# A change to a kernel

A Trainium2 kernel in raw Bass. Each change is traced through the code before it is run; then its result is given, and at the end why.

## The inputs

From the reference program:

~~~python
kernel_name = 'mk_recurrent_d1_jaxref_r4_34a3f0'
~~~

The reference program's inputs, by name, type and shape:

~~~text
L0_attn_x: float32 [4, 2048, 256]
L0_attn_Wq: float32 [256, 256]
L0_attn_bq: float32 [256]
L0_attn_Wk: float32 [256, 256]
L0_attn_bk: float32 [256]
L0_attn_Wv: float32 [256, 256]
L0_attn_bv: float32 [256]
L0_attn_gamma: float32 [1]
L0_ffn_w_gate: float32 [704, 256]
L0_ffn_w_up: float32 [704, 256]
L0_ffn_w_down: float32 [256, 704]
~~~

## The kernel

This version passes the check below. Parts that the changes do not touch are left out, as marked.

~~~python
from contextlib import ExitStack
import concourse.bass as bass
from concourse import mybir
from concourse.alu_op_type import AluOpType as ALU
ACT = mybir.ActivationFunctionType
AX = mybir.AxisListType
F32 = mybir.dt.float32
F16 = mybir.dt.float16
BF16 = mybir.dt.bfloat16
P = 128
D = 256
I = 704
BATCHES = 4
TOKENS = 2048
ROWS = BATCHES * TOKENS
PAIRS = ROWS // (2 * P)
PB = TOKENS // (2 * P)
# ... lines 18 to 22 left out
KD = D // P
NCH = 2 * I // P
LOCH = NCH // 2
# ... lines 26 to 34 stand in the diff
BIG = 2.0 ** 22
CUT = 1.5 * BIG
XSCALE = 256.0
# ... lines 38 to 40 left out
def build(nc, x, Wq, bq, Wk, bk, Wv, bv, gamma, w_gate, w_up, w_down, out):
    xf = x.rearrange("b c d -> (b c) d").rearrange("(u p j) d -> u p (j d)", p=P, j=2)
    of = out.rearrange("b c d -> (b c) d").rearrange("(u p j) d -> u p (j d)", p=P, j=2)
    with ExitStack() as ctx:
        def sb(name, shape, dt=F32):
            return ctx.enter_context(nc.sbuf_tensor(name, shape, dt))
# ... lines 47 to 50 left out
        GU = ps("GU", [P, 2, 2, 512])
        TR = ps("TR", [P, 2, 1024], F16)
        DS = ps("DS", [P, 512])
        G = ps("G", [P, 512])
        id16 = sb("id16", [P, P], F16)
# ... lines 56 to 62 stand in the diff
        wdT = sb("wdT", [P, NCH + LOCH + 1, D], F16)
        wqkv = sb("wqkv", [P, 2, KD, D])
        wqT = sb("wqT", [P, KD, D])
        wkT = sb("wkT", [P, KD, D])
# ... lines 67 to 81 left out
        xnT = sb("xnT", [P, RING, 2, 4, P], F16)
# ... lines 83 to 100 left out
        xqT = sb("xqT", [P, 2, 2, 4, P], F16)
# ... lines 102 to 111 left out
        hs2 = sb("hs2", [P, 2, 2 * HB], F16)
        ht = sb("ht", [P, 6 * D])
        hT = sb("hT", [P, 6 * D])
        hg = sb("hg", [P, 6 * D], F16)
        hq = sb("hq", [P, 2, 2, 2 * I], F16)
        hqT = sb("hqT", [P, 2, NCH, P], F16)
# ... lines 118 to 123 stand in the diff
        nrm = sb("nrm", [P, 4])
        inv = sb("inv", [P, 4])
        tqrow = sb("tqrow", [1, D])
        wvk = sb("wvk", [P, KD, D + 2])
        raw = sb("raw", [P, KD, D])
# ... lines 129 to 137 left out
        unm = sb("unm", [P, 1])
        Mx = sb("Mx", [P, 2, KD, D], F16)
# ... lines 140 to 150 left out
        spare = gring[:, :, :, :].rearrange("p a b c -> p (a b c)")[:, GUR * D:2 * GRING * D]
        w_t, w_T, w_g = ((a, b_, a) for a, b_ in ((ht, h[:, 1, :]), (hT, spare),
                                                  (hg, hqT[:, :, :, :].rearrange("p a b c -> p (a b c)"))))
        wn = xnat[:, RING - 9:RING, :, :].rearrange("p a b c -> p (a b c)")
# ... lines 155 to 158 left out
        names = """consts ones table w_in0 w_in1 w_in2 small_w x_in0 x_in1 stats aggr var_m var_e rstd nb_d xs_done xhi
            xlo xamax xss_d xrr_d xs1_d xs2_d xt_d xT_d xw_d xg_d xhiq xloq x_tr x_ev gu_d sil_d h_d ham_d
# ... lines 161 to 167 stand in the diff
        def wait(eng, name, value):
            if not (isinstance(value, int) and value <= 0):
                eng.wait_ge(S[name], value)
# ... lines 171 to 173 left out
        def ring(t, u, n):
            if isinstance(u, int):
                return t[:, u % n]
            k = t[:, bass.ds(u % n, 1)]
            dims = "b c" if len(t.shape) == 4 else "b c d"
            return k.rearrange(f"p a {dims} -> p (a b) {dims[2:]}")
        def rows(t, u):
            if isinstance(u, int):
                return t[u]
            return t[bass.ds(u.with_bounds(min_val=0, max_val=PAIRS - 1), 1)].rearrange("o p n -> p (o n)")
# ... lines 184 to 190 left out
            return ap.rearrange("p (n e) -> p n e", e=2)
        def spread(ap, blks):
# ... lines 193 to 202 stand in the diff
            return eng.snap(r, min_val=low, max_val=high)
        def drive(eng, iteration):
            for p in range(-LEADT, PB + 4):
                iteration(p, p % 2, 0, p - PB + 3)
            with eng.Fori(1, BATCHES - 1) as b:
                for i in range(4, PB + 4):
# ... lines 209 to 216 stand in the diff
                return on | dict(h=h_at is not None, e=p - LAGE < PAIRS, o=True)
            if isinstance(p, int):
                has = lambda u: 0 <= u < PAIRS
                return dict(xf=has(p + LEADA + 1), xa=has(p + LEADA), xb=has(p + LEADB), xt=has(p + LEADT), m=has(p), mb=has(p - 1),
                            h=has(p - LAGH), e=has(p - LAGE), o=has(p - LAGE - 1))
            return dict.fromkeys(("xf", "xa", "xb", "xt", "m", "mb", "h", "e", "o"), True)
        def at_end(p):
# ... lines 224 to 231 stand in the diff
                out_.append((wraw[:, r0 * D:r1 * D], [paired(gun[q][:, r0 * D:r1 * D]) for q in range(2)], (r1 - r0) * XB))
            off = [0, 64]
# ... lines 234 to 237 left out
        def gate_up_copies(r):
            wview = wgu[:, :, :, :, :].rearrange("p q k m n -> p (q k) m n")
            tv = GU[:, r % 2, 0, :].rearrange("p (c n) -> p c n", c=4)
# ... lines 241 to 260 left out
        def _(sp):
# ... lines 262 to 286 left out
            def iteration(p, k, b=0, i=-1, tail=False, h_at=None):
                on = active(p, tail, h_at)
                if on["xf"]:
                    load_x(p + LEADA + 1, (k + LEADA + 1) % 2)
                if isinstance(p, int) and p == PAIRS - 1:
                    for name, value in (("xs_done", PAIRS), ("xlo", PAIRS), ("xt_d", PAIRS), ("xg_d", PAIRS)):
# ... lines 293 to 299 stand in the diff
                    wait(sp, "o_d", e + 1)
                    sp.dma_start(rows(of, e), end_row(p) if at_end(p) else o[:, 1 - k]).then_inc(S[f"out_d{1 - k}"], 16)
            drive(sp, iteration)
            sp.wait_ge(S["out_d0"], 8 * PAIRS)
            sp.wait_ge(S["out_d1"], 8 * PAIRS)
        @block.gpsimd
        def _(pool):
# ... lines 307 to 315 left out
            pool.wait_ge(S["ones"], 1)
# ... lines 317 to 331 left out
            def x_low(p, k):
                u, q = p + LEADA, (k + LEADA) % 2
                wait(pool, "xhi", u + 1)
                slot = ring(xnat, u, RING)
                g.tensor_tensor(slot[:, :, D:2 * D], xs[:, q], slot[:, :, 0:D], ALU.subtract).then_inc(S["xlo"], 1)
            def x_divide(p, k):
                u, q = p + LEADA, (k + LEADA) % 2
# ... lines 339 to 349 left out
            x_rstd(-2)
            w_divide(2)
# ... lines 352 to 357 stand in the diff
                    wait(pool, "gram_d", 2 * b + 2)
                if on["mb"]:
                    u, q = p - 1, (k + 1) % 2
                    wait(pool, "hrr_d", u + 1)
# ... lines 362 to 368 stand in the diff
                    x_low(p, k)
                    x_divide(p, k)
                if on["o"]:
                    e = p - LAGE - 1
                    wait(pool, "y_d", 2 * e + 2)
                    if at_end(p):
                        pool.wait_ge(S["xend_in"], 16 * ENDS)
                        g.tensor_tensor(end_row(p), y[:, 1 - k], end_row(p), ALU.add).then_inc(S["o_d"], 1)
                    else:
# ... lines 378 to 392 stand in the diff
        @block.scalar
        def _(act):
# ... lines 395 to 401 left out
            def gate_up_out(r):
                act.wait_ge(S["w_tr"], r + 1)
                for dst, src in gate_up_copies(r):
                    last = a.copy(dst, src)
                last.then_inc(S["w_ev"], 1)
            def attention_weights_out():
                for i, dst in enumerate((wqT, wkT)):
                    act.wait_ge(S["a_tr"], i + 1)
                    a.copy(dst[:, :, :], G[:, :].rearrange("p (k n) -> p k n", k=KD)).then_inc(S["a_ev"], 1)
                act.wait_ge(S["wvs_mm"], 1)
                a.copy(wvs[:, :], G[:, 0:D + 2]).then_inc(S["wvs_ev"], 1)
            def silu(p, j, c):
                n = 4 * p + 2 * j + c
                wait(act, "gu_d", n + 1)
                wait(act, "h_d", n - 1)
                if isinstance(n, int) and n == 0:
                    act.wait_ge(S["wkapd"], 1)
                a.activation(sil[:, c], GU[:, c, 0, 0:CH], ACT.Silu, scale=wkap[:, 0:1]).then_inc(S["sil_d"], 1)
            def hidden_out(p, j):
                n = 2 * (p - LAGH) + j
                wait(act, "down_d", n - 1)
                wait(act, "hA_tr", n + 1)
# ... lines 424 to 442 stand in the diff
                u = p + LEADB
                wait(act, "xt_d", u + 1)
# ... lines 445 to 450 left out
            def x_norm(p, k):
                u, q = p + LEADA, (k + LEADA) % 2
                wait(act, "nb_d", u + 1)
                wait(act, "xlo", u - 1)
# ... lines 455 to 463 left out
                a.copy(ring(xnat, u, RING)[:, :, 0:D], xs[:, q]).then_inc(S["xhi"], 1)
            act.wait_ge(S["consts"], 3)
            a.activation(sil[:, 0, 0:4], half[:, :], ACT.Silu).then_inc(S["table"], 1)
# ... lines 467 to 475 left out
            def down_out(p, j):
                for i, (n, c0, nc_) in down_slots(p, j):
                    act.wait_ge(S["w_tr"], GUR + i + 1)
                    a.copy(wdT[:, c0:c0 + nc_, n * P:(n + 1) * P],
                           TR[:, (i + j) % 2, 0:nc_ * P].rearrange("p (c m) -> p c m", m=P)).then_inc(S["w_ev"], 1)
            def iteration(p, k, b=0, i=-1, tail=False, h_at=None):
                on = active(p, tail, h_at)
                h_p = p if h_at is None else h_at
                if i == 3:
                    wait(act, "gram_d", 2 * b + 2)
                if on["xa"]:
                    x_norm(p, k)
                if on["m"]:
                    silu(p, 0, 0)
                down_out(p, 0)
                if on["h"]:
                    hidden_out(h_p, 0)
                if on["xb"]:
                    x_abs(p, k)
                if on["m"]:
                    silu(p, 0, 1)
# ... lines 497 to 503 stand in the diff
                    silu(p, 1, 0)
                down_out(p, 1)
                if on["h"]:
                    hidden_out(h_p, 1)
# ... lines 508 to 514 stand in the diff
        @block.vector
        def _(dve):
            v = nc.vector
            v.memset(ones32[:, :], 1.0).then_inc(S["ones"], 1)
            v.memset(lift[:, :], 0.0).then_inc(S["bpre"], 1)
            v.memset(Rx[:, :], 0.0).then_inc(S["bpre"], 1)
# ... lines 521 to 527 stand in the diff
            v.memset(lift[0:1, :], XSCALE).then_inc(S["bpre"], 1)
            v.memset(lift[32:33, :], XSCALE).then_inc(S["bpre"], 1)
            def x_front(p, k):
                u, q = p + LEADA, (k + LEADA) % 2
# ... lines 532 to 534 left out
            def x_var(p, part):
                u = p + LEADA
# ... lines 537 to 539 left out
                if part == 1:
# ... lines 541 to 543 left out
                    v.tensor_scalar(ve[:, :], mv[:, :, 1], EPS_LN, 1.0 / XSCALE ** 2, ALU.add, ALU.mult).then_inc(S["var_e"], 1)
            def x_scales(p, k, part):
                u, q = p + LEADA, (k + LEADA) % 2
                if part == 0:
                    wait(dve, "xs_done", u + 1)
                    v.tensor_reduce(xam[:, :], xs[:, q].rearrange("p j (b k) -> p (j b) k", b=XB), AX.X, ALU.max, apply_absolute_value=True).then_inc(S["xamax"], 1)
                if part == 1:
                    wait(dve, "xamax", u + 1)
                    v.tensor_scalar(xss[:, q], xam[:, :], TIE / 6.0, 1e-12 * XSCALE, ALU.mult, ALU.max).then_inc(S["xss_d"], 1)
# ... lines 553 to 560 left out
            def x_round(p, k, part):
                u, q = p + LEADB, (k + LEADB) % 2
                if part == 0:
                    wait(dve, "xT_d", u + 1)
                    v.scalar_tensor_tensor(xt[:, :], xT[:, :], CUT, xt[:, :], ALU.max, ALU.add).then_inc(S["xw_d"], 1)
# ... lines 566 to 575 left out
            def h_mul(p, k, j, c):
# ... lines 577 to 580 left out
                v.scalar_tensor_tensor(h[:, k, (2 * j + c) * CH:(2 * j + c + 1) * CH], GU[:, c, 1, 0:CH], wkap[:, 0:1],
                                       sil[:, c], ALU.mult, ALU.mult).then_inc(S["h_d"], 1)
            def h_scales(p, k, part):
                u, q = p, k
                if part == 0:
                    wait(dve, "h_d", 4 * u + 4)
# ... lines 587 to 594 left out
            def h_parts(p, k, part):
                u, q = p - 1, (k + 1) % 2
                if part == 0:
                    v.tensor_reduce(hmx[:, :], hss[:, :].rearrange("p (j b) -> p j b", j=2), AX.X, ALU.max).then_inc(S["hmx_d"], 1)
                if part == 1:
                    wait(dve, "hmx_d", u + 1)
                    v.reciprocal(hbe[:, :], hmx[:, :]).then_inc(S["hbe_d"], 1)
                    wait(dve, "g_d", 2 * (u - 1))
# ... lines 603 to 613 left out
            def h_round(p, k, part):
                u, q = p - 1, (k + 1) % 2
                if part == 0:
                    wait(dve, "hT_d", u + 1)
                    v.scalar_tensor_tensor(ht[:, 0:2 * I], hT[:, 0:2 * I], CUT, ht[:, 0:2 * I], ALU.max, ALU.add).then_inc(S["hw_d"], 1)
# ... lines 619 to 629 left out
            def e_mul(p, k, j, m_on):
                e = p - LAGE
                n = 2 * e + j
                wait(dve, "s_d", n + 1)
                wait(dve, "g_d", n + 1)
                if j == 0:
                    wait(dve, "o_d", e - 1)
                v.scalar_tensor_tensor(y[:, k, j * D:(j + 1) * D], s_bank(k, j, m_on), unm[:, 0:1],
                                       ring(gring, e, GRING)[:, j], ALU.mult, ALU.mult).then_inc(S["y_d"], 1)
            def answer(b, step):
                down = 1.0 / XSCALE ** 2
                if step in ("gram0", "gram1"):
                    m = int(step == "gram1")
                    wait(dve, "gram_d", 2 * b + m + 1)
                    v.tensor_scalar(HLs[:, m], G[:, D:2 * D], down, None, ALU.mult).then_inc(S["gram_e1"], 1)
                    wait(dve, "gram_e1", 2 * b + m + 1)
                    if m:
                        v.tensor_copy(As[:, 1, 0:P], HLs[:, 1, 0:P])
# ... lines 648 to 655 stand in the diff
                if step in ("t1q", "t1k"):
                    i, t1 = (0, t1q) if step == "t1q" else (1, t1k)
                    wait(dve, "t1_mm", 2 * b + i + 1)
                    for m in range(KD):
                        last = v.scalar_tensor_tensor(t1[:, m], bbc[:, i], scol[:, m:m + 1], G[:, m * D:(m + 1) * D],
                                                      ALU.mult, ALU.add)
                    last.then_inc(S["t1_ev"], 1)
                if step == "cols":
                    wait(dve, "col_mm", b + 1)
                    v.tensor_tensor(tcol[:, :], G[:, 0:4], bcolc[:, :], ALU.add).then_inc(S["tcol_d"], 1)
                    v.tensor_tensor(tqrow[:, :], G[0:1, D:2 * D], cbq[:, :], ALU.add).then_inc(S["row_ev"], 1)
                    wait(dve, "tcol_d", b + 1)
                    v.tensor_tensor(nrm[:, :], tcol[:, :], bcol[:, :], ALU.mult).then_inc(S["nrm1"], 1)
                if step == "norms":
                    wait(dve, "norm_mm", b + 1)
                    wait(dve, "nrm1", b + 1)
                    v.tensor_tensor(nrm[:, :], G[:, 0:4], nrm[:, :], ALU.add).then_inc(S["nrm2"], 1)
# ... lines 673 to 677 left out
                if step == "raw":
                    wait(dve, "raw_mm", b + 1)
                    v.tensor_copy(raw[:, :, :], G[:, :].rearrange("p (k n) -> p k n", k=KD)).then_inc(S["raw_ev"], 1)
                cs = css[:, :].rearrange("p (n c) -> p n c", c=2)
                if step == "tailor":
# ... lines 683 to 685 left out
                    v.tensor_copy(css[:, :], G[:, 0:4]).then_inc(S["cs_ev"], 1)
                    wait(dve, "cs_ev", b + 1)
                    v.scalar_tensor_tensor(den[:, :], tcol[:, 0:2], EPS_SUM, cs[:, :, 1], ALU.mult, ALU.add).then_inc(S["den1"], 1)
# ... lines 689 to 691 left out
                    v.tensor_scalar(den[:, :], den[:, :], float(D), None, ALU.add).then_inc(S["den3"], 1)
# ... lines 693 to 699 left out
                    for i in range(2):
                        v.scalar_tensor_tensor(mt[:, i, i * P:(i + 1) * P], wvs[:, i * P:(i + 1) * P], gt[:, i:i + 1], id32[:, :],
                                               ALU.mult, ALU.add).then_inc(S["tmp_d"], 1)
# ... lines 703 to 705 left out
                if step == "product":
# ... lines 707 to 710 left out
                    for i in range(2):
                        v.scalar_tensor_tensor(mt[:, i, 0:D], G[:, i * D:(i + 1) * D], gi[:, i:i + 1], mt[:, i, 0:D],
                                               ALU.mult, ALU.add).then_inc(S["mt_d"], 1)
                        v.scalar_tensor_tensor(mt[:, i, D:D + 1], cs[:, i, 0:1], gi[:, i:i + 1], rt[:, i:i + 1],
# ... lines 715 to 721 stand in the diff
                    wait(dve, "kap1", 2 * b + 2)
                    v.tensor_scalar(kap[:, :], kap[:, :], MTOP, None, ALU.mult).then_inc(S["kap_d"], 1)
                    wait(dve, "kap_d", b + 1)
                    wait(dve, "m_tr", b + 1)
                    gm = G[:, :].rearrange("p (k n) -> p k n", k=KD)
# ... lines 727 to 733 stand in the diff
                    v.scalar_tensor_tensor(Rx[32:33, :], G[0:1, 0:D], kap[0:1, 0:1], Rx[0:1, :], ALU.mult,
                                           ALU.subtract).then_inc(S["mats"], 1)
            def w_scales(z):
# ... lines 737 to 739 left out
                v.tensor_reduce(wam[:, own], src.rearrange("p (b k) -> p b k", k=BLK),
                                AX.X, ALU.max, apply_absolute_value=True).then_inc(S["wamax"], 1)
# ... lines 742 to 745 left out
            def w_largest():
                for m, own in enumerate((slice(0, GUR * XB), slice(192, 192 + 4 * CB))):
                    v.tensor_reduce(wmax[:, m:m + 1], wam[:, own], AX.X, ALU.max).then_inc(S["wmaxd"], 1)
            def w_parts():
# ... lines 750 to 752 left out
                v.tensor_scalar(wkap[:, 0:1], wbeta[:, 0:1], 1.0 / (XSCALE * TIE * TIE), None, ALU.mult).then_inc(S["wkapd"], 1)
# ... lines 754 to 764 left out
            def w_round(z):
# ... lines 766 to 768 left out
                v.scalar_tensor_tensor(w_t[z][:, 0:n], w_T[z][:, 0:n], CUT, w_t[z][:, 0:n], ALU.max, ALU.add).then_inc(S["wwd"], 1)
# ... lines 770 to 825 left out
            dve.wait_ge(S["bpre"], 8)
# ... lines 827 to 838 stand in the diff
                if on["xa"]:
                    x_scales(p, k, 0)
                if on["xf"]:
                    wait(dve, "stats", 2 * (p + LEADA + 1) + 2)
# ... lines 843 to 850 left out
                attention(0, 1)
# ... lines 852 to 857 left out
                if on["mb"]:
# ... lines 859 to 866 stand in the diff
                    h_parts(p, k, 4)
# ... lines 868 to 871 left out
                if on["mb"]:
# ... lines 873 to 878 stand in the diff
                    h_round(p, k, 1)
                attention(1, 0)
# ... lines 881 to 884 left out
                attention(1, 1)
                if on["mb"]:
# ... lines 887 to 894 stand in the diff
                    h_scales(p, k, 2)
            drive(dve, iteration)
        @block.tensor
# ... lines 898 to 904 stand in the diff
                if i:
                    pe.wait_ge(S["a_ev"], i)
                for k in range(KD):
                    for n in range(KD):
                        last = t.transpose(G[:, k * D + n * P:k * D + (n + 1) * P], wqkv[:, i, n, k * P:(k + 1) * P], id32[:, :])
                last.then_inc(S["a_tr"], 1)
            pe.wait_ge(S["a_ev"], 2)
            for m in range(KD):
                last = t.matmul(G[:, 0:D + 2], ones32[:, :], wvx[:, m], start=(m == 0), stop=(m == KD - 1))
# ... lines 914 to 929 left out
            def down_transposes(p, j):
                for i, (n, c0, nc_) in down_slots(p, j):
# ... lines 932 to 934 left out
                    pe.wait_ge(S["x_ev"], 2 * (p + LEADT) + j)
# ... lines 936 to 939 left out
            def hidden_transposes(p, k, j, c, x_on):
# ... lines 941 to 946 left out
                if (j, c) == (0, 0):
                    if isinstance(u, int) and u == 0:
                        pe.wait_ge(S["x_ev"], 2 * (LAGH + LEADT) - 1)
                    else:
                        wait(pe, "hB_ev", 2 * u)
                if (j, c) == (0, 1):
                    if isinstance(u, int) and u + LAGH + LEADT > PAIRS:
                        wait(pe, "hA_ev", 2 * u)
                    else:
                        wait(pe, "x_ev", 2 * (u + LAGH + LEADT))
                if (j, c) == (1, 0):
                    wait(pe, "hB_ev", 2 * u + 1)
                if (j, c) == (1, 1):
                    if x_on:
                        wait(pe, "x_ev", 2 * (u + LAGH + LEADT) + 1)
# ... lines 962 to 967 left out
            def row_transposes(p, k, j, h_on):
                u, q = p + LEADT, (k + LEADT) % 2
                if j == 0:
                    wait(pe, "xhiq", u + 1)
                    wait(pe, "xloq", u + 1)
                    wait(pe, "xlo", u + 1)
                wait(pe, "x_ev", 2 * u - 1 + j)
                if h_on:
                    wait(pe, "hA_ev", 2 * (p - LAGH) + 1 + j)
# ... lines 977 to 980 left out
                slot = ring(xnat, u, RING)
                for z in range(4):
                    t.transpose(TR[:, j, z * P:(z + 1) * P], xq[:, q, j, z // 2, z % 2 * P:(z % 2 + 1) * P], id16[:, :])
                for z in range(4):
                    last = t.transpose(TR[:, j, (4 + z) * P:(5 + z) * P], slot[:, j, z * P:(z + 1) * P], id16[:, :])
                last.then_inc(S["x_tr"], 1)
            def gate_up(p, k, j, c):
                n = 4 * p + 2 * j + c
                if c == 0:
                    wait(pe, "x_ev", 2 * p + 1 + j)
                wait(pe, "h_d", n - 1)
                terms = [(0, 0), (1, 0), (1, 1)]
                for i, (a_, b_) in enumerate(terms):
                    for kc in range(KD):
                        for m in range(2):
# ... lines 996 to 1060 stand in the diff
                    for k in range(KD):
                        for c in range(KD):
                            from_ = As if (k, c) == (1, 0) else HLs
                            last = t.transpose(G[:, k * D + c * P:k * D + (c + 1) * P], from_[:, c, k * P:(k + 1) * P], id32[:, :])
                    last.then_inc(S["lh_tr"], 1)
                if step in ("t1q", "t1k"):
                    wT = wqT if step == "t1q" else wkT
                    wait(pe, "G_ev", b + 1)
                    if step == "t1k":
                        wait(pe, "t1_ev", 2 * b + 1)
                    for m in range(KD):
                        for k in range(KD):
                            last = t.matmul(G[:, m * D:(m + 1) * D], Gs[:, k, m * P:(m + 1) * P], wT[:, k],
                                            start=(k == 0), stop=(k == KD - 1))
# ... lines 1075 to 1080 stand in the diff
                                t.matmul(G[:, 2 * i + n:2 * i + n + 1], wT[:, k, n * P:(n + 1) * P], scol[:, k:k + 1],
                                         start=(k == 0), stop=(k == KD - 1))
                    for k in range(KD):
                        last = t.matmul(G[0:1, D:2 * D], scol[:, k:k + 1], wqT[:, k], start=(k == 0), stop=(k == KD - 1))
                    last.then_inc(S["col_mm"], 1)
                if step == "norms":
                    wait(pe, "raw_ev", b + 1)
                    wait(pe, "prod_d", 2 * b + 2)
                    for i in range(2):
                        for n in range(KD):
                            last = t.matmul(G[:, 2 * i + n:2 * i + n + 1], prod[:, i, 0, n * P:(n + 1) * P], ones32[:, 0:1],
                                            start=True, stop=True)
                    last.then_inc(S["norm_mm"], 1)
                if step == "raw":
                    wait(pe, "t1_ev", 2 * b + 2)
                    for m in range(KD):
                        for k in range(KD):
                            t.matmul(G[:, m * D:(m + 1) * D], wkT[:, k, m * P:(m + 1) * P], t1q[:, k], start=(k == 0), stop=False)
                        last = t.matmul(G[:, m * D:(m + 1) * D], brow[:, 1, m * P:(m + 1) * P], tqrow[:, :], start=False, stop=True)
                    last.then_inc(S["raw_mm"], 1)
                if step == "tailor":
                    wait(pe, "nrm2", b + 1)
                    wait(pe, "wvk_d", b + 1)
                    for i in range(KD):
                        for m in range(KD):
                            last = t.matmul(G[:, 2 * i:2 * i + 2], raw[:, m, i * P:(i + 1) * P], wvk[:, m, D:D + 2],
                                            start=(m == 0), stop=(m == KD - 1))
                    last.then_inc(S["cs_mm"], 1)
                if step == "product":
                    wait(pe, "cs_ev", b + 1)
                    for i in range(KD):
                        for m in range(KD):
# ... lines 1113 to 1125 stand in the diff
                    last.then_inc(S["r_tr"], 1)
            def iteration(p, k, b=0, i=-1, tail=False, h_at=None):
# ... lines 1128 to 1139 stand in the diff
                        hidden_transposes(h_p, k, j, 1, on["xt"])
                    attention(j, 0)
                    if on["m"]:
                        gate_up(p, k, j, 1)
                    if on["xt"]:
# ... lines 1145 to 1153 stand in the diff
        "L0_attn_gamma", "L0_ffn_w_gate", "L0_ffn_w_up", "L0_ffn_w_down"]
_OUT = (4, 2048, 256)
# ... lines 1156 to 1169 left out
~~~

## The check

Each version is built for the chip and then run in the instruction-level simulator with its race detector on. The run must end, and the outputs must be finite and agree with the reference within bounds. A version can fail by a data race, a semaphore race, a deadlock, NaN or inf, wrong values, a read of memory that it has not written, or a refusal by the build. The simulator fills memory that was never written with NaN and refuses most reads of bytes that still belong to an earlier tile.

## Change 1, to the kernel above

~~~diff
--- before.py
+++ after.py
@@ -26,9 +26,9 @@
 GUR = 2 * I // P
 R0 = (GUR + 1) // 2
 RING = 12
-GRING = 8
+GRING = 10
 ENDS = PB - 1
-LEADA, LEADB, LEADT, LAGH, LAGE = 3, 2, 1, 2, PB
+LEADA, LEADB, LEADT, LAGH, LAGE = 3, 2, 1, 2, PB + 2
 EPS_LN = 1e-5
 EPS_SUM = 1e-6
 TIE = 1.0 + 2.0 ** -22
@@ -56,7 +56,6 @@
         id32 = sb("id32", [P, P])
         ones32 = sb("ones32", [P, P])
         perm16 = sb("perm16", [P, P], F16)
-        one16 = sb("one16", [P, 2], F16)
         lift = sb("lift", [P, P], F16)
         half = sb("half", [P, 4])
         wgu = sb("wgu", [P, 2, KD, 4, CH], F16)
@@ -118,6 +117,8 @@
         HLs = sb("HLs", [P, KD, D])
         As = sb("As", [P, KD, D])
         Gs = sb("Gs", [P, KD, D])
+        xsum = sb("xsum", [P, 2, 2 * PB])
+        ssum = sb("ssum", [P, 2])
         scol = sb("scol", [P, 2])
         t1q, t1k, prod = HLs, As, wqkv
         tcol = sb("tcol", [P, 4])
@@ -161,7 +162,7 @@
             hss_d hrr_d hmx_d hbe_d hsp_d hs1_d hs2_d hun_d ht_d hT_d hw_d hg_d hhiq hloq hA_tr hB_tr hA_ev
             hB_ev down_d g_d s_d y_d o_d xe_in0 xe_in1 xend_in out_d0 out_d1 wamax wmaxd walld wbet wkapd wssd wrrd
             ws1d ws2d wtd wTd wwd wgd whid wlod dupd w_tr w_ev wd_ev a_tr a_ev wvs_mm wvs_ev bpre gram_d
-            gram_e1 gram_e2 sum_mm sum_ev lh_tr G_ev t1_mm t1_ev prod1 prod_d col_mm norm_mm tcol_d
+            gram_e1 gram_e2 sum_rd sum_ev lh_tr G_ev t1_mm t1_ev prod1 prod_d col_mm norm_mm tcol_d
             nrm1 nrm2 row_ev inv_d wvk_d raw_mm raw_ev cs_mm cs_ev pm_mm den1 den2 den3 den4 gt_d gi_d rt_d
             tmp_d mt_d mtop_d mall_d kap1 kap_d m_tr r_tr mhi_d rhi_d mats""".split()
         S = {n: sem(n) for n in names}
@@ -193,10 +194,20 @@
             return ap.rearrange("p (n o e) -> p n o e", o=1, e=2).broadcast_to([P, blks // 2, BLK, 2])
         def spread_in_order(ap, blks):
             return ap.rearrange("p (n e o) -> p n e o", o=1, e=2).broadcast_to([P, blks // 2, 2, BLK])
-        STEPS = {(0, 0, 0): "sums", (0, 0, 1): "gram0", (0, 1, 0): "gram1", (0, 1, 1): "cols",
-                 (1, 0, 0): "turn", (1, 0, 1): "t1q", (1, 1, 0): "t1k", (1, 1, 1): "raw",
-                 (2, 0, 0): "norms", (2, 0, 1): "weigh", (2, 1, 0): "tailor", (2, 1, 1): "product",
-                 (3, 0, 0): "high_low", (3, 0, 1): "row"}
+        ASKS = {(-1, 1, 2): "gram0_first", (0, 0, 1): "gram0_last", (1, 0, 1): "gram1", (2, 0, 1): "cols",
+                (2, 1, 0): "turn", (2, 1, 2): "t1q", (3, 0, 1): "t1k", (3, 1, 1): "raw", (4, 0, 0): "norms",
+                (4, 0, 2): "tailor", (4, 1, 0): "product", (5, 0, 0): "high_low", (5, 0, 1): "row"}
+        ANSWERS = {(0, 1, 0): "gram0", (1, 1, 0): "gram1", (2, 0, 0): "sums", (2, 1, 0): "cols", (2, 1, 1): "turn",
+                   (3, 0, 0): "t1q", (3, 1, 0): "t1k", (4, 0, 0): "raw", (4, 0, 1): "norms", (4, 0, 2): "weigh",
+                   (4, 1, 0): "tailor", (4, 1, 1): "product", (5, 0, 0): "high_low", (5, 0, 1): "row"}
+        ASKS_END = {(-1, 1, 2): "gram0_first", (0, 0, 1): "gram0_last", (1, 0, 1): "gram1", (2, 0, 1): "cols",
+                    (2, 1, 0): "turn", (2, 1, 1): "t1q", (2, 1, 2): "t1k", (3, 0, 0): "raw", (3, 0, 1): "norms",
+                    (3, 0, 2): "tailor", (3, 1, 1): "product", (4, 1, 2): "high_low_row"}
+        ANSWERS_END = {(0, 1, 0): "gram0", (1, 1, 0): "gram1", (2, 0, 0): "sums", (2, 1, 0): "cols", (2, 1, 1): "turn",
+                       (2, 1, 2): "t1q", (3, 0, 0): "t1k", (3, 0, 1): "raw", (3, 0, 2): "norms", (3, 1, 0): "weigh",
+                       (3, 1, 1): "tailor", (3, 1, 2): "product", (4, 1, 2): "high_low_row"}
+        def at_step(table, table_end, b, at):
+            return (table_end if isinstance(b, int) and b == BATCHES - 1 else table).get(at)
         def own_value(eng, value, low, high):
             r = eng.alloc_register()
             eng.reg_add(r, value, 0)
@@ -209,8 +220,8 @@
                     iteration(b * PB + i, i % 2, b, i - PB + 3)
             for p in range(3 * PB + 4, PAIRS + 1):
                 iteration(p, p % 2, BATCHES - 1, p - 4 * PB + 3)
-            for p in range(PAIRS + 1, PAIRS + PB + 1):
-                iteration(p, p % 2, tail=True, h_at=PAIRS + 1 if p == PAIRS + 3 else None)
+            for p in range(PAIRS + 1, PAIRS + LAGE + 1):
+                iteration(p, p % 2, BATCHES - 1, p - 4 * PB + 3, tail=True, h_at=p if p == PAIRS + 1 else None)
         def active(p, tail, h_at):
             if tail:
                 on = dict.fromkeys(("xf", "xa", "xb", "xt", "m", "mb"), False)
@@ -224,8 +235,11 @@
             return isinstance(p, int) and p - LAGE - 1 >= PAIRS - ENDS
         def end_row(p):
             return xend[p - (LAGE + 1) - (PAIRS - ENDS)]
+        def pending(p):
+            before = active(p - 1, False, None)
+            return before["e"] and before["m"]
         def s_bank(k, j, m_on):
-            return G[:, 0:D] if m_on else GU[:, j, k, 0:D]
+            return DS[:, D:2 * D] if m_on else GU[:, j, k, 0:D]
         def w_units():
             out_ = []
             for r0, r1 in ((0, R0), (R0, GUR)):
@@ -293,7 +307,7 @@
                         sp.wait_ge(S[name], value)
                     for z in range(ENDS):
                         sp.dma_start(xend[z], rows(xf, PAIRS - ENDS + z)).then_inc(S["xend_in"], 16)
-                if on["e"] and not tail and not (isinstance(p, int) and p - LAGE >= PAIRS - ENDS):
+                if on["e"] and not (isinstance(p, int) and p - LAGE >= PAIRS - ENDS):
                     sp.dma_start(xe[:, k], rows(xf, p - LAGE)).then_inc(S[f"xe_in{k}"], 16)
                 if on["o"]:
                     e = p - LAGE - 1
@@ -352,6 +366,12 @@
             x_low(-2, 0)
             x_divide(-2, 0)
             x_rstd(-1)
+            def norm_products(b):
+                for z, (t1, wT) in enumerate(((t1q, wqT), (t1k, wkT))):
+                    wait(pool, "t1_ev", 2 * b + z + 1)
+                    g.tensor_tensor(prod[:, z], t1[:, :, :], wT[:, :, :], ALU.mult).then_inc(S["prod1"], 1)
+                    wait(pool, "prod1", 2 * b + z + 1)
+                    g.tensor_tensor(prod[:, z, 0], prod[:, z, 0], prod[:, z, 1], ALU.add).then_inc(S["prod_d"], 1)
             def iteration(p, k, b=0, i=-1, tail=False, h_at=None):
                 on = active(p, tail, h_at)
                 if i == 3:
@@ -362,7 +382,10 @@
                     wait(pool, "hg_d", u)
                     g.tensor_tensor(paired(ht[:, 0:2 * I]), paired(h[:, q]), spread(hrr[:, q], 4 * CB),
                                     ALU.mult).then_inc(S["ht_d"], 1)
-                if i == 2:
+                last_batch = isinstance(b, int) and b == BATCHES - 1
+                if last_batch and i == 3:
+                    norm_products(b)
+                if i == (3 if last_batch else 4):
                     wait(pool, "nrm2", b + 1)
                     g.tensor_tensor(inv[:, :], nrm[:, :], half[:, :], ALU.pow).then_inc(S["inv_d"], 1)
                 if on["xa"]:
@@ -378,15 +401,11 @@
                         wait(pool, f"xe_in{1 - k}", 8 * (e - (1 - k)) + 16)
                         wait(pool, f"out_d{1 - k}", 8 * (e - (1 - k)))
                         g.tensor_tensor(o[:, 1 - k], y[:, 1 - k], xe[:, 1 - k], ALU.add).then_inc(S["o_d"], 1)
-                if i == 1:
-                    for z, (t1, wT) in enumerate(((t1q, wqT), (t1k, wkT))):
-                        wait(pool, "t1_ev", 2 * b + z + 1)
-                        g.tensor_tensor(prod[:, z], t1[:, :, :], wT[:, :, :], ALU.mult).then_inc(S["prod1"], 1)
-                        wait(pool, "prod1", 2 * b + z + 1)
-                        g.tensor_tensor(prod[:, z, 0], prod[:, z, 0], prod[:, z, 1], ALU.add).then_inc(S["prod_d"], 1)
+                if i == 3 and not last_batch:
+                    norm_products(b)
                 if on["xf"]:
                     x_rstd(p + 1)
-                if i == 2:
+                if i == (3 if last_batch else 4):
                     wait_apart(pool, "mtop_d", b + 1)
                     g.partition_all_reduce(mall[:, :], mtop[:, :], P, bass.bass_isa.ReduceOp.max).then_inc(S["mall_d"], 1)
             drive(pool, iteration)
@@ -424,19 +443,26 @@
                 a.copy(hqT[:, j, 0:6], TR[:, j, 0:6 * P].rearrange("p (c m) -> p c m", m=P)).then_inc(S["hA_ev"], 1)
                 wait(act, "hB_tr", n + 1)
                 a.copy(hqT[:, j, 6:NCH], TR[:, 1 - j, 0:5 * P].rearrange("p (c m) -> p c m", m=P)).then_inc(S["hB_ev"], 1)
-            def rows_out(p, k, j, e_on):
+            def rows_out(p, k, j, e_on, b, i):
                 u, q = p + LEADT, (k + LEADT) % 2
+                at = (i + PB - 2) % PB * 2
+                if i == 2 and j == 0:
+                    wait(act, "sum_ev", b + 1)
                 wait(act, "x_tr", 2 * u + j + 1)
                 wait(act, "gu_d", 4 * (u - 1))
                 if e_on:
                     wait(act, "s_d", 2 * (p - LAGE))
                 a.copy(xqT[:, q, j], TR[:, j, 0:512].rearrange("p (c m) -> p c m", m=P))
-                a.copy(ring(xnT, u, RING)[:, j], TR[:, j, 512:1024].rearrange("p (c m) -> p c m", m=P)).then_inc(S["x_ev"], 1)
+                rows_ = ring(xnT, u, RING)[:, j].rearrange("p (z m) t -> p z m t", m=KD)
+                from_ = TR[:, j, 512:1024].rearrange("p (z m t) -> p z m t", z=2, m=KD)
+                for m in range(KD):
+                    last = a.activation(rows_[:, :, m], from_[:, :, m], ACT.Copy, accum_out=xsum[:, m, at + j:at + j + 1])
+                last.then_inc(S["x_ev"], 1)
             def g_out(p, k, j, e_on):
                 u = p - LAGH
                 wait(act, "down_d", 2 * u + j + 1)
                 if e_on:
-                    wait(act, "y_d", 2 * (p - LAGE))
+                    wait(act, "y_d", 2 * (p - LAGE - 1))
                 a.activation(ring(gring, u, GRING)[:, j], DS[:, 0:D], ACT.Silu,
                              scale=hun[:, (k - LAGH) % 2, j:j + 1]).then_inc(S["g_d"], 1)
             def x_abs(p, k):
@@ -497,7 +523,7 @@
                 if on["mb"]:
                     h_abs(p)
                 if on["xt"]:
-                    rows_out(p, k, 0, on["e"])
+                    rows_out(p, k, 0, on["e"], b, i)
                 if on["h"]:
                     g_out(h_p, k, 0, on["e"])
                 if on["m"]:
@@ -508,7 +534,7 @@
                 if on["m"]:
                     silu(p, 1, 1)
                 if on["xt"]:
-                    rows_out(p, k, 1, on["e"])
+                    rows_out(p, k, 1, on["e"], b, i)
                 if on["h"]:
                     g_out(h_p, k, 1, on["e"])
             drive(act, iteration)
@@ -521,7 +547,6 @@
             v.memset(wvx[:, :, D + 1:D + 2], 1.0).then_inc(S["bpre"], 1)
             for n in range(2):
                 v.memset(dn[1][n][:, 0:64], 0.0).then_inc(S["dupd"], 1)
-            v.memset(one16[:, :], 1.0).then_inc(S["ones"], 1)
             dve.wait_ge(S["consts"], 4)
             v.tensor_copy(paired_in_order(perm16[:, :]), in_order(id16[:, :])).then_inc(S["ones"], 1)
             dve.wait_ge(S["bpre"], 3)
@@ -648,8 +673,10 @@
                     v.scalar_tensor_tensor(As[:, m, m * P:D], G[:, m * P:D], down, HLs[:, m, m * P:D],
                                            ALU.mult, ALU.add).then_inc(S["gram_e2"], 1)
                 if step == "sums":
-                    wait(dve, "sum_mm", b + 1)
-                    v.tensor_scalar(scol[:, :], G[:, 0:2], 1.0 / XSCALE, None, ALU.mult).then_inc(S["sum_ev"], 1)
+                    wait(dve, "x_ev", 2 * (b + 1) * PB)
+                    v.tensor_reduce(ssum[:, :], xsum[:, :, :], AX.X, ALU.add).then_inc(S["sum_rd"], 1)
+                    wait(dve, "sum_rd", b + 1)
+                    v.tensor_scalar(scol[:, :], ssum[:, :], 1.0 / XSCALE, None, ALU.mult).then_inc(S["sum_ev"], 1)
                 if step == "turn":
                     wait(dve, "lh_tr", b + 1)
                     v.tensor_tensor(Gs[:, :, :], G[:, :].rearrange("p (k n) -> p k n", k=KD), As[:, :, :], ALU.add).then_inc(S["G_ev"], 1)
@@ -715,7 +742,7 @@
                                                ALU.mult, ALU.add).then_inc(S["mt_d"], 1)
                     wait(dve, "mt_d", 4 * b + 4)
                     v.tensor_reduce(mtop[:, :], mt[:, :, :], AX.XY, ALU.max, apply_absolute_value=True).then_inc(S["mtop_d"], 1)
-                if step == "high_low":
+                if step in ("high_low", "high_low_row"):
                     wait(dve, "mall_d", b + 1)
                     v.tensor_scalar(unm[:, :], mall[:, :], 1.0 / (MTOP * XSCALE), None, ALU.mult).then_inc(S["kap1"], 1)
                     v.reciprocal(kap[:, :], mall[:, :]).then_inc(S["kap1"], 1)
@@ -727,7 +754,7 @@
                     v.tensor_scalar(Mx[:, 0], gm, kap[:, 0:1], None, ALU.mult).then_inc(S["mhi_d"], 1)
                     wait(dve, "mhi_d", b + 1)
                     v.scalar_tensor_tensor(Mx[:, 1], gm, kap[:, 0:1], Mx[:, 0], ALU.mult, ALU.subtract).then_inc(S["mats"], 1)
-                if step == "row":
+                if step in ("row", "high_low_row"):
                     wait(dve, "r_tr", b + 1)
                     v.tensor_scalar(Rx[0:1, :], G[0:1, 0:D], kap[0:1, 0:1], None, ALU.mult).then_inc(S["rhi_d"], 1)
                     wait(dve, "rhi_d", b + 1)
@@ -827,12 +854,15 @@
             def iteration(p, k, b=0, i=-1, tail=False, h_at=None):
                 on = active(p, tail, h_at)
                 def attention(j, c):
-                    if (i, j, c) in STEPS:
-                        if STEPS[(i, j, c)] == "high_low":
-                            wait(dve, "y_d", 2 * (p - LAGE))
-                        answer(b, STEPS[(i, j, c)])
+                    step = at_step(ANSWERS, ANSWERS_END, b, (i, j, c))
+                    if step in ("high_low", "high_low_row"):
+                        wait(dve, "y_d", 2 * b * PB)
+                    if step:
+                        answer(b, step)
                 if on["m"]:
                     h_mul(p, k, 0, 0)
+                if not tail and pending(p):
+                    e_mul(p - 1, 1 - k, 1, True)
                 attention(0, 0)
                 if on["xf"]:
                     x_front(p + 1, 1 - k)
@@ -859,8 +889,9 @@
                     h_parts(p, k, 3)
                 if on["xf"]:
                     x_var(p + 1, 1)
-                if on["e"]:
-                    e_mul(p, k, 0, on["m"])
+                if on["e"] and not on["m"]:
+                    e_mul(p, k, 0, False)
+                attention(0, 2)
                 if on["xb"]:
                     x_round(p, k, 0)
                 if on["mb"]:
@@ -873,6 +904,8 @@
                     h_round(p, k, 0)
                 if on["m"]:
                     h_mul(p, k, 1, 0)
+                if on["e"] and on["m"]:
+                    e_mul(p, k, 0, True)
                 if on["xb"]:
                     x_round(p, k, 2)
                 if on["mb"]:
@@ -887,8 +920,8 @@
                     h_round(p, k, 3)
                 if on["m"]:
                     h_scales(p, k, 0)
-                if on["e"]:
-                    e_mul(p, k, 1, on["m"])
+                if on["e"] and not on["m"]:
+                    e_mul(p, k, 1, False)
                 attention(1, 2)
                 if on["m"]:
                     h_scales(p, k, 1)
@@ -898,7 +931,7 @@
         def _(pe):
             t = nc.tensor
             pe.wait_ge(S["consts"], 5)
-            pe.wait_ge(S["ones"], 3)
+            pe.wait_ge(S["ones"], 2)
             pe.wait_ge(S["small_w"], 16 * (8 + 3 * KD))
             pe.wait_ge(S["bpre"], 3)
             for i in range(2):
@@ -996,65 +1029,51 @@
                             last = t.matmul(GU[:, c, m, 0:CH], xqT[:, k, j, 2 * a_ + kc], wgu[:, b_, kc, 2 * m + c],
                                             start=(i == 0 and kc == 0), stop=(i == 2 and kc == KD - 1))
                 last.then_inc(S["gu_d"], 1)
-            def down_product(p, k, j):
+            def down_product(p, k, j, m_on):
                 n = 2 * (p - LAGH) + j
                 wait(pe, "hA_ev", n + 1)
                 wait(pe, "hB_ev", n + 1)
                 wait(pe, "g_d", n)
+                wait(pe, "y_d", 2 * (min(p, PAIRS) if isinstance(p, int) else p) - 2 * LAGE + (j if m_on else 0))
                 for z in range(NCH):
                     t.matmul(DS[:, 0:D], hqT[:, j, z], wdT[:, z], start=(z == 0), stop=False)
                 for z in range(LOCH + 1):
                     last = t.matmul(DS[:, 0:D], hqT[:, j, LOCH + z], wdT[:, NCH + z], start=False, stop=(z == LOCH))
                 last.then_inc(S["down_d"], 1)
-            def s_product(p, k, j, b, last_step, m_on):
+            def s_product(p, k, j, b, first, m_on):
                 e = p - LAGE
                 n = 2 * e + j
                 bank = s_bank(k, j, m_on)
-                if m_on or (isinstance(p, int) and p == PAIRS):
-                    wait(pe, "y_d", n)
+                if m_on:
+                    wait(pe, "g_d", 2 * (p - LAGH) + j + 1)
+                elif p == PAIRS:
+                    pe.wait_ge(S["h_d"], 4 * PAIRS)
                 else:
                     wait(pe, "y_d", n - 3)
-                if isinstance(p, int) and p == PAIRS and j == 0:
-                    pe.wait_ge(S["h_d"], 4 * PAIRS)
-                if last_step:
-                    wait(pe, *answered(b, last_step))
+                if first:
+                    wait(pe, "mats", 2 * b + 2)
                 slot = ring(xnT, e, RING)
                 for i, (a_, b_) in enumerate(((1, 0), (0, 0), (0, 1))):
                     for kc in range(KD):
                         t.matmul(bank, slot[:, j, 2 * a_ + kc], Mx[:, b_, kc], start=(i == 0 and kc == 0), stop=False)
                 t.matmul(bank, lift[:, :], Rx[:, :], start=False, stop=True).then_inc(S["s_d"], 1)
-            def answered(b, step):
-                return {"gram0": ("gram_e2", 2 * b + 1), "gram1": ("gram_e2", 2 * b + 2), "sums": ("sum_ev", b + 1),
-                        "turn": ("G_ev", b + 1), "t1q": ("t1_ev", 2 * b + 1), "t1k": ("t1_ev", 2 * b + 2),
-                        "cols": ("nrm1", b + 1), "norms": ("nrm2", b + 1), "weigh": ("nrm2", b + 1),
-                        "raw": ("raw_ev", b + 1), "tailor": ("cs_ev", b + 1),
-                        "product": ("mt_d", 4 * b + 4), "high_low": ("mats", 2 * b + 1), "row": ("mats", 2 * b + 2)}[step]
             def tile(first, n):
                 return ring(xnat, first + n // 2, RING)[:, n % 2]
             def ask(b, step):
                 tiles = TOKENS // P
-                if step in ("sums", "gram0", "gram1"):
+                if step in ("gram0_first", "gram0_last", "gram1"):
                     first = b * PB if isinstance(b, int) else own_value(pe, b * PB, PB, (BATCHES - 2) * PB)
-                if step in ("gram0", "gram1"):
                     m = int(step == "gram1")
-                    wait(pe, "xlo", (b + 1) * PB)
-                    wait(pe, "xhi", (b + 1) * PB)
-                    wait(pe, *(("gram_e2", 2 * b + 1) if m else ("sum_ev", b + 1)))
-                    for n in range(tiles):
+                    n0, n1 = {"gram0_first": (0, PB), "gram0_last": (PB, tiles), "gram1": (0, tiles)}[step]
+                    wait(pe, "xlo", b * PB + n1 // 2)
+                    wait(pe, "xhi", b * PB + n1 // 2)
+                    wait(pe, *(("gram_e2", 2 * b + 1) if m else ("mats", 2 * b)))
+                    for n in range(n0, n1):
                         x_ = tile(first, n)
                         last = t.matmul(G[:, m * P:2 * D], x_[:, m * P:(m + 1) * P], x_[:, m * P:2 * D],
                                         start=(n == 0), stop=(n == tiles - 1))
-                    last.then_inc(S["gram_d"], 1)
-                if step == "sums":
-                    wait(pe, "xlo", (b + 1) * PB)
-                    wait(pe, "xhi", (b + 1) * PB)
-                    for m in range(KD):
-                        for n in range(tiles):
-                            x_ = tile(first, n)
-                            for z in range(2):
-                                last = t.matmul(G[:, m:m + 1], x_[:, z * D + m * P:z * D + (m + 1) * P], one16[:, 0:1],
-                                                start=(n == 0 and z == 0), stop=(n == tiles - 1 and z == 1))
-                    last.then_inc(S["sum_mm"], 1)
+                    if n1 == tiles:
+                        last.then_inc(S["gram_d"], 1)
                 if step == "turn":
                     wait(pe, "nrm1", b + 1)
                     wait(pe, "row_ev", b + 1)
@@ -1075,6 +1094,7 @@
                     last.then_inc(S["t1_mm"], 1)
                 if step == "cols":
                     wait(pe, "gram_e2", 2 * b + 2)
+                    wait(pe, "sum_ev", b + 1)
                     for i, wT in enumerate((wqT, wkT)):
                         for n in range(KD):
                             for k in range(KD):
@@ -1113,13 +1133,13 @@
                             last = t.matmul(G[:, i * D:(i + 1) * D], raw[:, m, i * P:(i + 1) * P], wvk[:, m, 0:D],
                                             start=(m == 0), stop=(m == KD - 1))
                     last.then_inc(S["pm_mm"], 1)
-                if step == "high_low":
+                if step in ("high_low", "high_low_row"):
                     wait(pe, "mt_d", 4 * b + 4)
                     for k in range(KD):
                         for i in range(KD):
                             last = t.transpose(G[:, k * D + i * P:k * D + (i + 1) * P], mt[:, i, k * P:(k + 1) * P], id32[:, :])
                     last.then_inc(S["m_tr"], 1)
-                if step == "row":
+                if step in ("row", "high_low_row"):
                     wait(pe, "mats", 2 * b + 1)
                     for i in range(KD):
                         last = t.transpose(G[0:1, i * P:(i + 1) * P], mt[:, i, D:D + 1], id32[:, :])
@@ -1128,12 +1148,16 @@
                 on = active(p, tail, h_at)
                 h_p = p if h_at is None else h_at
                 def attention(j, c):
-                    if (i, j, c) in STEPS:
-                        wait(pe, "y_d", 2 * (p - LAGE) + j + c // 2)
-                        ask(b, STEPS[(i, j, c)])
+                    step = at_step(ASKS, ASKS_END, b, (i, j, c))
+                    if step:
+                        ask(b, step)
                 for j in range(2):
                     if on["m"]:
                         gate_up(p, k, j, 0)
+                    if j == 0 and not tail and pending(p):
+                        s_product(p - 1, 1 - k, 1, b, False, True)
+                    if j == 1 and on["e"] and on["m"]:
+                        s_product(p, k, 0, b, i == 5, True)
                     down_transposes(p, j)
                     if on["h"]:
                         hidden_transposes(h_p, k, j, 0, on["xt"])
@@ -1145,9 +1169,9 @@
                         row_transposes(p, k, j, on["h"])
                     attention(j, 1)
                     if on["h"]:
-                        down_product(h_p, k, j)
-                    if on["e"]:
-                        s_product(p, k, j, b, STEPS.get((i, j, 1)) or STEPS.get((i, j, 0)), on["m"])
+                        down_product(h_p, k, j, on["m"])
+                    if on["e"] and not on["m"]:
+                        s_product(p, k, j, b, i == 5 and j == 0, False)
                     attention(j, 2)
             drive(pe, iteration)
 _INS = ["L0_attn_x", "L0_attn_Wq", "L0_attn_bq", "L0_attn_Wk", "L0_attn_bk", "L0_attn_Wv", "L0_attn_bv",
~~~

### Trace

**Step 1. Hunks in order.**
- Constants: `GRING` 8→10 and `LAGE` `PB`→`PB + 2` (8→10); `ring(gring…)`, `spare`, every `p - LAGE`.
- Buffers: `one16` removed; `xsum` [128,2,16] and `ssum` [128,2] added.
- Semaphores: `sum_mm` becomes `sum_rd`.
- Tables: `STEPS` becomes four tables and `at_step`.
- `drive`: tail runs to `PAIRS + LAGE`, with `h_at` at p=33.
- `pending`; `s_bank` moves from G to `DS[:, D:2 * D]`.
- SP: `xe` loads continue in the tail.
- Pool: `norm_products`, `inv` and `mall` move to other iterations.
- ACT: `rows_out` gains `accum_out`; `g_out` waits for `2 * (p - LAGE - 1)`.
- DVE: one memset gone; `sums` reads `xsum`; `high_low_row`; `e_mul` moved.
- PE: `ones` wait 3→2; `down_product` waits on `y_d`; new `s_product` waits; gram0 split; `sums` matmuls gone.

**Step 2. Trip numbers.** `PB`=8 and `PAIRS`=32. `i` is p−8b−5. The first loop has p=-1..11 (i=-6..6). `Fori` has b=1,2 with i=-1..6. Then p=28..32 gives i=-1..3 at b=3, and the tail p=33..42 gives i=4..13. The first product of batch b is e=8b, p=8b+10, i=5, matching `i == 5`. Tail `e` is on through p=41 (e=31); p=42 does the last output. `h` at p=33 handles u=31, the last one. `end_row` runs 0 at p=36 to 6 at p=42. Counts agree.

**Step 3. Can DS be touched by two engines at once?** The lower half belongs to down/`g_out` (ACT), the upper half to s/`e_mul` (DVE), in one bank, so the PSUM page's collision warning applies.
`s_product(p,0)` waits `g_d` ≥ 2(p−2)+1, which is the `g_out` of the preceding down. Pending `s_product(p-1,1)` waits `g_d` ≥ 2(p−2), again all earlier `g_out`.
`down_product(p,0)` waits `y_d` ≥ 2(p−10), the pending `e_mul`; `down_product(p,1)` waits one more, the `e_mul` of j=0. At p=20: 20, then 21. Each PE write therefore follows the previous reader, and ACT never reads beside DVE. At p=32 and 33 the value is `2 * min(p,32) - 20` = 44, supplied by the pending `e_mul` at p=32. The down group's start clears the bank's written bits, but the s group has already stopped and been read. Closed by the `y_d` wait.

**Step 4. GU bank in the tail.** At p=32 `elif p == PAIRS` waits `h_d` 128, so every gate/up reader is finished. Later `n - 3` covers reuse four products back. That matches `GU[:, j, k]` alternating with k.

**Step 5. Rings.** gring: `g_out` writes u=p−2 over p−12. Its reader finishes at `y_d` = 2(p−11), exactly `2 * (p - LAGE - 1)`. xnT: `rows_out` writes p+1 over p−11, which pending s still reads in iteration p. `wait(act, "s_d", 2 * (p - LAGE))` covers both halves of p−11, and PE issues the pending product before the row transposes that ACT also needs. For p=11: `s_d` ≥ 2, slot 0. No overwrite and no cycle.

**Step 6. Do y, xe and out parities survive?** `LAGE` remains even. `e_mul(p - 1, 1 - k, 1, True)` writes `y[:, 1 - k]`, where j=0 of that pair went. Pool reads it after `y_d` 2(p−10). xe is loaded for e=0..24, the last at p=34, now in the tail; SP's previous iteration already waited for `o_d` of e−2, the prior user of the slot. `at_end` takes over at e=25. Consistent.

**Step 7. The column sums.** `at` = (i+6)%8·2, and u=p+1=8b+i+6, so columns 0..15 are filled once per batch. Flat order in TR is hi m0, hi m1, lo m0, lo m1, matching `(z m t)`. The sum over z and t for fixed m is the channel sum, with the partition as channel inside m, as `scol` needs. The fp16 Copy has an fp32 accumulator, which the ScalarE page allows in general terms. DVE waits `x_ev` 16(b+1), which reaches u=8b+7 at p=8b+6; the step runs at p=8b+7. The next batch's first write is also at i=2, guarded by `wait(act, "sum_ev", b + 1)`. DVE answers at (2,0,0), before anything requiring that `rows_out`. At b=3, i=2, `xt` is off and nothing waits. PE `cols` waits `sum_ev`. All bytes are written before the reduce.

**Step 8. Split gram.** `gram0_first` reads tiles 0..7, pairs 8b..8b+3, after `xlo` 8b+4. `gram0_last` waits 8b+8, produced by Pool at p=8b+4. G is not written in between because s left it. The earlier G reader is covered by `mats` 2b. gram1 is issued at p=8b+6; xnat slot 8b is reused at p=8b+9, after ACT and Pool waited `gram_d` 2b+2 at i=3. Accumulation stays whole: start only at n=0, stop only at n=15.

**Step 9. Middle-batch ask/answer order.** cols: ask (2,0,1), answer (2,1,0); turn asks at (2,1,0) on `nrm1`. DVE before that point needs `e_mul(p,0)`, whose product PE issued before attention(1,0). t1q goes (2,1,2)→(3,0,0), t1k (3,0,1)→(3,1,0), raw (3,1,1)→(4,0,0). norms at PE (4,0,0) needs `raw_ev` and `prod_d`; Pool supplied the latter at i=3. Pool's `inv` at i=4 waits `nrm2` from (4,0,1), and weigh at (4,0,2) follows. Tailor's `wvk_d` is from that weigh. product is answered at (4,1,1), then `mall` ends Pool's i=4. No edge points back.

**Step 10. Last batch at p=32.** Pool runs `norm_products` after t1k at (3,0,0), then `inv` after norms at (3,0,2). PE blocks at (3,0,2) for `wvk_d` from weigh at DVE (3,1,0). Before that DVE needs `e_mul(32,0)`; PE issued its product before attention(0,2). Tailor and product follow at (3,1,1) and (3,1,2). `high_low_row` at p=33 asks after `s_product(33,1)`; the `mats` 2b+1 it waits for comes from the first half of the same answer. `hrr_d`'s producing line is left out, so that edge is judged only by its wait.

**Step 11. When may Mx, Rx and unm change?** The answer waits `y_d` 16b, so e<8b is complete, including the pending half in the middle batches (emitted before attention(0,0)). At b=3, 48 is reached by `e_mul(33,1)` before attention(1,2). New products wait `mats` 2b+2. Neither old nor new products meet mixed matrices.

**Step 12. Aliases and space.** `spare` grows from 1280 to 2304 elements and starts at the same place. `HLs`/`t1q` reuse follows through `prod_d`, `norm_mm` and `nrm2`. Growth is 4096+128+8 bytes less `one16`; most allocations are left out, so no total can be formed. `ones` now reaches 2, matching the PE wait.

**Step 13. Forecast.** No fault was reached. The riskiest new access is s in DS beside down, closed by `wait(pe, "y_d", …)` and the `g_d` wait. Second is `xsum` reuse, closed by `sum_ev`. Remaining doubt lies in unseen allocations. The version is expected to pass.

Verdict before the run: it passes the check (chance of passing: 83 in 100).

### Result

The version passed the check. It also gave the right result on a Trainium2 chip.

## Why change 1 passed

A near version failed with a data race:

~~~text
RaceCondition: Single-core race (core 0)
WRITE(unm) without proper synchronization with prior op READ(unm) which is DVE instruction #1356, but this WRITE is only synchronized with DVE instructions through #1354.
Prior Instruction I-5327 : DVE TensorScalarPtr wait:S[g_d]>=48 out=[dt.float32@y_set+768:[[1024, 128], [1, 256]]] in=[dt.float32@GU_set+1536:[[2048, 128], [1, 256]], dt.float32@unm_set:[[1, 128], [1, 1]], dt.float32@gring_set+1792:[[5120, 128], [1, 256]]] op0=AluOpType.mult reverse0=False op1=AluOpType.mult reverse1=False apply_transpose=False is_tensor_scalar_addr=False is_scalar_tensor_tensor=True is_tensor_tensor_scan=False negate_second_output=False  update:S[y_d]++1
[cut]
~~~

From that version to this one:

~~~diff
--- before.py
+++ after.py
@@ -856,6 +856,6 @@
                 def attention(j, c):
                     step = at_step(ANSWERS, ANSWERS_END, b, (i, j, c))
-                    if step == "high_low":
-                        wait(dve, "y_d", 2 * (p - LAGE))
+                    if step in ("high_low", "high_low_row"):
+                        wait(dve, "y_d", 2 * b * PB)
                     if step:
                         answer(b, step)
~~~

The place that the near version breaks is the rewrite of `unm`, which `e_mul` reads as its per-partition scalar. For the last batch the rewrite sits in "high_low_row" at (4, 1, 2), p=33, right after `e_mul(p, k, 1, False)`. Both run on DVE.

The near version waited only for `step == "high_low"`, so this merged step had no `y_d` wait. Its message names the reader: y_set+768 is k=1, j=1; GU_set+1536 is `GU[:, 1, 1, 0:D]`; `g_d` ≥ 48 gives n=47, pair e=23. That is `e_mul` at p=33. The unprinted writer is likely `v.tensor_scalar(unm[:, :], mall[:, :], ...)` at b=3.

The passing version waits for `2 * b * PB` = 48, exactly that reader's increment. The old expression, `2 * (p - LAGE)`, would give 46 at p=33 and miss both halves of e=23 (not run). At p=8b+10, where "high_low" runs in the other batches, both expressions give 16b, so those were already covered.

The rule comes from the message: the checker demands proper synchronization, a wait or an explicit drain, between a DVE read and a later DVE write of the same bytes. The Trainium skill's Vector page warns of same-engine read-after-write. The near version's effect there was not run.

The trace in hindsight. Step 11 decided it: it found that `y_d` reaches 48 through `e_mul(33,1)` before attention(1,2), the very pair in the near version's message. Step 13 ranked the shared DS bank as the riskiest access and did not name `unm`; the waits it cites there do hold (20 then 21 at p=20, 44 at p=32 and 33). Step 12 could not total the memory because allocations are left out, and step 10 judged the `hrr_d` edge by its wait alone. The pass settles both doubts for this version: it fits, and it ends.

To carry over. When a step is merged under a new name and moved to another iteration, check that every guard selected by the old name also matches the new one, and recompute its value at the new trip: here 48 was needed where `2 * (p - LAGE)` gives 46.
